# A change to a kernel

A Trainium2 kernel in raw Bass. Each change is traced through the code before it is run; then its result is given, and at the end why.

## The inputs

From the reference program:

~~~python
kernel_name = 'mk_conv_seq_d2_conv_nchw128_r4_8f1e76'
~~~

The reference program's inputs, by name, type and shape:

~~~text
x: float32 [8, 32, 32, 32]
L0_conv_ln1_g: float32 [32]
L0_conv_ln1_b: float32 [32]
L0_conv_scale: float32 [1]
L0_conv_q1: float32 [32, 32, 1, 1]
L0_conv_q3: float32 [32, 32, 3, 3]
L0_conv_k1: float32 [32, 32, 1, 1]
L0_conv_k3: float32 [32, 32, 3, 3]
L0_conv_v1: float32 [32, 32, 1, 1]
L0_conv_v3: float32 [32, 32, 3, 3]
L0_conv_o_w: float32 [32, 32, 1, 1]
L0_conv_ln2_g: float32 [32]
L0_conv_ln2_b: float32 [32]
L0_conv_g1: float32 [64, 32, 1, 1]
L0_conv_g3: float32 [64, 64, 3, 3]
L0_conv_i1: float32 [64, 32, 1, 1]
L0_conv_i3: float32 [64, 64, 3, 3]
L0_conv_r1: float32 [32, 64, 1, 1]
L1_conv_conv1_w: float32 [32, 32, 3, 3]
L1_conv_conv1_b: float32 [32]
L1_conv_conv2_w: float32 [32, 32, 3, 3]
L1_conv_conv2_b: float32 [32]
L1_conv_mask_w: float32 [32, 32, 3, 3]
L1_conv_mask_b: float32 [32]
L1_conv_q_w: float32 [32, 32, 1, 1]
L1_conv_q_b: float32 [32]
L1_conv_k_w: float32 [32, 32, 1, 1]
L1_conv_k_b: float32 [32]
L1_conv_v_w: float32 [32, 32, 1, 1]
L1_conv_v_b: float32 [32]
~~~

## The kernel

This version passes the check below. Parts that the changes do not touch are left out, as marked.

~~~python
from contextlib import ExitStack
import concourse.bass as bass
from concourse import mybir
F32 = mybir.dt.float32
BF16 = mybir.dt.bfloat16
ALU = mybir.AluOpType
ACT = mybir.ActivationFunctionType
AX = mybir.AxisListType
P = 128
B, C, H, W = 8, 32, 32, 32
PAIRS = B // 2
R = P // C
RH = H // R
BLK = RH * W
PW = W + 2
PLANE = (H + 2) * W
D = 4
EC = 64
EPS = 1e-5
SLOPE = 0.2
BANK = 512
TH, TW = 4, 8
KH, KW = TH + 2, TW + 2
KEYS = KH * KW
TA, TB = RH // TH, W // TW
UNITS = 2 * TA * TB
UPB = UNITS // 2
KSLOT = 64
GI_BANKS = (1, 3, 2, 0)
K_EQ, K_HEAD, K_SELJ, K_AVG, K_ID, K_WIN = 0, 32, 160, 164, 292, 420
K_END = K_WIN + UPB * KEYS
V_BC1, V_BC2, V_BM, V_BQ, V_BK, V_BV, V_SCALE, V_LN, V_OW = 0, 1, 2, 3, 4, 5, 6, 7, 7 + 4 * W
V_END = V_OW + D * C
class Signal:
    def __init__(self, sem, per_pair, start):
        self.sem, self.per_pair, self.start = sem, per_pair, start
    def at(self, pair, k):
        assert k or self.start, self.sem
        return pair * self.per_pair + (k + self.start)
    def before(self, pair):
        return self.at(pair, 0)
    def done(self, pair):
        return self.at(pair, self.per_pair)
def build(nc, x, shape_consts, vectors, w1_qkv, w3_qkv, w1_gi, w3_gi, conv_w, l1_qkv, r1_t, out):
    with ExitStack() as ctx:
        def sb(name, shape, dt=F32):
            return ctx.enter_context(nc.sbuf_tensor(name, shape, dt))
        def sem(name):
            return ctx.enter_context(nc.semaphore(name))
# ... lines 50 to 53 left out
        ps = ctx.enter_context(nc.psum_tensor("ps", [P, 8, BANK], F32))
# ... lines 55 to 73 left out
        x_res = sb("x_res", [P, 2, BLK])
        x1 = sb("x1", [P, 2, BLK])
# ... lines 76 to 128 left out
        g_qkt_sb = signal("qkt_in_sbuf", 2)
        g_v4 = signal("v4_in_psum", 1, start=1)
        g_v4_sb = signal("v4_in_sbuf", 1)
        g_gram = signal("gram_in_psum", 1, start=1)
        g_score = signal("score_steps", 11)
# ... lines 134 to 136 left out
        g_x1 = signal("x1_done", 1)
# ... lines 138 to 141 left out
        g_x2 = signal("x2_done", 1, start=1)
# ... lines 143 to 167 left out
        g_o1 = signal("out1_in_sbuf", 1)
        g_res = signal("residual_steps", 2, start=1)
        g_fin = signal("final_steps", 3, start=1)
        g_out = signal("out_stored", 16 * R, start=1)
        block = ctx.enter_context(nc.Block())
        x_dram = x.rearrange("b c (r q) w -> r c b (q w)", r=R)
        out_dram = out.rearrange("b c (r q) w -> r c b (q w)", r=R)
        def alone(engine):
            engine.wait_ge(s_zero, Z_PADS)
        def flat(t):
            return t.rearrange("p i m -> p (i m)")
        def plane(t):
            return t[:, :, :].rearrange("p i (y x) -> p i y x", x=W)
        def shift_copies(copy, src, planes, s, row_blocks):
            cut_left, cut_right = max(1 - s, 0), max(s - 1, 0)
            n = W - cut_left - cut_right
            for r in row_blocks:
                ins = copy(plane(planes)[C * s:C * s + C, :, 1 + RH * r:1 + RH * r + RH, cut_left:cut_left + n],
                           src[C * r:C * r + C, :, :].rearrange("p i (y x) -> p i y x", x=W)
                           [:, :, :, cut_right:cut_right + n])
            return ins
        Z_PADS = 7
        @block.sync
        def _(sp):
            def load(dst, loaded, pair):
                for r in range(R):
                    sp.dma_start(dst[C * r:C * r + C, :, :],
                                 x_dram[r][:, bass.ts(pair, 2), :]).then_inc(loaded.sem, 16)
            load(x_norm, g_xn, 0)
            sp.dma_start(vec[:, :], vectors).then_inc(s_consts, 16)
            sp.dma_start(w1a[:, :], w1_qkv).then_inc(s_w, 16)
            sp.dma_start(w3a[:, :, :, :], w3_qkv).then_inc(s_w, 16)
            sp.dma_start(w1b[:, :], w1_gi).then_inc(s_w, 16)
            sp.dma_start(w3b[:, :, :, :], w3_gi).then_inc(s_w, 16)
            for g in signals:
                if g.start:
                    sp.sem_inc(g.sem, g.start)
            sp.wait_ge(s_zero, Z_PADS)
            load(x_res, g_x, 0)
            def ln1_planes(pair):
                sp.wait_ge(g_v4.sem, g_v4.before(pair))
                sp.wait_ge(g_ln[0].sem, g_ln[0].done(pair))
                for r in range(R):
                    start = (1 + RH * r) * W
                    sp.dma_start(sh_ln1[C:2 * C, :, start:start + BLK], ln1_out[C * r:C * r + C])\
                      .then_inc(planes_by["ln1"]["dma"].sem, 16)
            def store(pair):
                alone(sp)
                sp.wait_ge(g_fin.sem, g_fin.done(pair))
                for r in range(R):
                    sp.dma_start(out_dram[r][:, bass.ts(pair, 2), :], out_s[C * r:C * r + C, :, :])\
                      .then_inc(g_out.sem, 16)
            def load_norm(pair):
                alone(sp)
                sp.wait_ge(g_ln[0].sem, g_ln[0].at(pair - 1, 2))
                load(x_norm, g_xn, pair)
            def load_res(pair):
                alone(sp)
                sp.wait_ge(g_x1.sem, g_x1.done(pair - 1))
                load(x_res, g_x, pair)
            def step(pair, more):
                if more:
                    load_norm(pair + 2)
                    ln1_planes(pair + 2)
                    load_res(pair + 2)
                store(pair)
            ln1_planes(0)
            load_norm(1)
            load_res(1)
            ln1_planes(1)
            with sp.Fori(0, PAIRS - 2) as pair:
                step(pair, True)
            step(PAIRS - 2, False)
            store(PAIRS - 1)
            sp.wait_ge(g_out.sem, g_out.done(PAIRS - 1))
        @block.gpsimd
        def _(pool):
            for t in (sh_ln1, sh_ln2, sh_x2, sh_in, xm):
                nc.gpsimd.memset(t[:], 0.0).then_inc(s_zero, 1)
            nc.gpsimd.memset(neg_half[:, :], -0.5).then_inc(s_zero, 1)
            nc.gpsimd.memset(ones[:, :], 1.0).then_inc(s_zero, 1)
            pool.wait_ge(s_zero, Z_PADS)
            def rstd(n, pair):
                g, rs = g_ln[n], g_rs[n]
                pool.wait_ge(g.sem, g.at(pair, 5))
                nc.gpsimd.tensor_tensor(ln_s[n][:, 3, :], ln_s[n][:, 2, :], neg_half[:, :], ALU.pow)\
                  .then_inc(rs.sem, 1)
            def inorm_rstd(pair):
                pool.wait_ge(g_in.sem, g_in.at(pair, 6))
                nc.gpsimd.tensor_tensor(sts[:, 6, :], sts[:, 4, :], neg_half[:, 0:2], ALU.pow)\
                  .then_inc(g_inr.sem, 1)
            def residual(pair):
                pool.wait_ge(g_xm.sem, g_xm.at(pair, 1))
                pool.wait_ge(g_fin.sem, g_fin.before(pair))
                nc.gpsimd.tensor_tensor(omm[:, :], ones[:, :], msk[:, :], ALU.subtract)\
                  .then_inc(g_res.sem, 1)
                pool.wait_ge(g_o1.sem, g_o1.done(pair))
                pool.wait_ge(g_x2.sem, g_x2.done(pair))
                nc.gpsimd.tensor_tensor(res[:, :], out1[:, :], flat(x2[:, :, :]), ALU.add)\
                  .then_inc(g_res.sem, 1)
            def step(pair, more):
                inorm_rstd(pair)
                if more:
                    rstd(0, pair + 2)
                rstd(1, pair + 1)
                residual(pair)
            rstd(0, 0)
            rstd(1, 0)
            rstd(0, 1)
            with pool.Fori(0, PAIRS - 2) as pair:
                step(pair, True)
            step(PAIRS - 2, False)
            inorm_rstd(PAIRS - 1)
            residual(PAIRS - 1)
        @block.scalar
        def _(act):
            act.dma_start(kc[:, :], shape_consts).then_inc(s_consts, 16)
            act.wait_ge(s_zero_bd, 3)
            act.dma_start(w_conv[0:3 * C, :, :, :], conv_w).then_inc(s_diag, 16)
            for r in range(R):
                act.dma_start(w_bd[C * r:C * r + C, :, C * r:C * r + C], l1_qkv).then_inc(s_diag, 16)
            for h in range(2):
                act.dma_start(w_r1[EC * h:EC * h + EC, h, :], r1_t).then_inc(s_diag, 16)
            def squares(n, pair):
                g, sq = g_ln[n], g_sq[n]
                act.wait_ge(g.sem, g.at(pair, 2))
                nc.scalar.activation(ln_q[n][:, :, :], ln_c[n][:, :, :], ACT.Square).then_inc(sq.sem, 1)
            def act_copy(o, i):
                return nc.scalar.activation(o, i, ACT.Copy)
            def planes(name, src, dst, src_ready, reader, pair):
                act.wait_ge(src_ready.sem, src_ready.done(pair))
                act.wait_ge(reader.sem, reader.before(pair))
                if name != "ln1":
                    shift_copies(act_copy, src, dst, 1, (R - 1,))
                shift_copies(act_copy, src, dst, 2, range(R)).then_inc(planes_by[name]["act"].sem, 1)
            def qk_t_evac(pair, i):
                act.wait_ge(g_qkt.sem, g_qkt.at(pair, i + 1))
                act.wait_ge(g_gram.sem, g_gram.before(pair))
                nc.scalar.activation(qk_t[:, i, :], ps[:, i, :], ACT.Copy).then_inc(g_qkt_sb.sem, 1)
            def v4_evac(pair):
                act.wait_ge(g_v4.sem, g_v4.done(pair))
                act.wait_ge(g_y.sem, g_y.before(pair))
                nc.scalar.activation(v4[:, :, :].rearrange("p i m -> p (i m)"), ps[:, 2, :], ACT.Copy)\
                  .then_inc(g_v4_sb.sem, 1)
            def load_exp_table():
                nc.scalar.activation(table_in[:, :], vec[:, V_SCALE:V_SCALE + 1], ACT.Exp)
            def head_exp(pair):
                act.wait_ge(g_score.sem, g_score.at(pair, 5))
                nc.scalar.activation(sm[:, 2, :], sm[:, 1, :], ACT.Exp).then_inc(g_pexp.sem, 1)
            def gelu(pair, n):
                act.wait_ge(g_i.sem, g_i.at(pair, n + 1))
                act.wait_ge(g_gi.sem, g_gi.before(pair))
                nc.scalar.activation(gate[EC:P, n, :], ps[0:EC, GI_BANKS[n], :], ACT.Gelu).then_inc(g_gelu.sem, 1)
            def conv1_evac(pair):
                act.wait_ge(g_c1.sem, g_c1.done(pair))
                act.wait_ge(g_act.sem, g_act.before(pair))
                nc.scalar.activation(hc[:, :, :].rearrange("p i m -> p (i m)"), ps[:, 4, :], ACT.Identity,
                                     bias=vec[:, V_BC1:V_BC1 + 1]).then_inc(g_c1_sb.sem, 1)
# ... lines 326 to 337 left out
            def q_evac(pair):
                act.wait_ge(g_q.sem, g_q.done(pair))
                act.wait_ge(g_s.sem, g_s.before(pair))
                for r in range(R // 2):
                    rows = slice(C * r, C * r + C)
                    nc.scalar.activation(q_bd[rows, :, r, :],
                                         ps[rows, 4, :].rearrange("p (u m) -> p u m", u=UNITS), ACT.Identity,
                                         bias=vec[rows, V_BQ:V_BQ + 1]).then_inc(g_q_sb.sem, 1)
# ... lines 346 to 361 left out
            def window_exp(pair):
                act.wait_ge(g_sm.sem, g_sm.at(pair, 2))
                nc.scalar.activation(prob[:, :, 0:KEYS], prob[:, :, 0:KEYS], ACT.Exp).then_inc(g_we.sem, 1)
# ... lines 365 to 374 left out
            act.wait_ge(s_wready, 8)
            def ln1_planes(pair):
                planes("ln1", ln1_out, sh_ln1, g_ln[0], g_v4, pair)
            def ln2_planes(pair):
                planes("ln2", ln2_out, sh_ln2, g_ln[1], g_i, pair)
            def x2_planes(pair):
                planes("x2", x2, sh_x2, g_x2, g_c1, pair)
            def in_planes(pair):
                planes("in", act_in, sh_in, g_lr, g_c2, pair)
            def step(pair, more):
                load_exp_table()
                qk_t_evac(pair + 1, 0)
                conv1_evac(pair)
                qk_t_evac(pair + 1, 1)
                head_exp(pair + 1)
                v4_evac(pair + 1)
                in_planes(pair)
                if more:
                    squares(0, pair + 2)
                tanh_mask(pair)
                q_evac(pair)
                squares(1, pair + 1)
                k_evac(pair)
                out1_evac(pair)
                key_windows(pair)
                ln2_planes(pair + 1)
                window_exp(pair)
                gelu(pair + 1, 0)
                gelu(pair + 1, 1)
                probs_t(pair)
                if more:
                    ln1_planes(pair + 2)
                gelu(pair + 1, 2)
                gelu(pair + 1, 3)
                x2_planes(pair + 1)
            squares(0, 0)
            ln1_planes(0)
            qk_t_evac(0, 0)
            qk_t_evac(0, 1)
            v4_evac(0)
            head_exp(0)
            squares(1, 0)
            ln2_planes(0)
            gelu(0, 0)
            gelu(0, 1)
            squares(0, 1)
            gelu(0, 2)
            gelu(0, 3)
            x2_planes(0)
            ln1_planes(1)
            with act.Fori(0, PAIRS - 2) as pair:
                step(pair, True)
            step(PAIRS - 2, False)
            last = PAIRS - 1
            conv1_evac(last)
            in_planes(last)
            tanh_mask(last)
            out1_evac(last)
            q_evac(last)
            k_evac(last)
            key_windows(last)
            window_exp(last)
            probs_t(last)
        @block.vector
        def _(dve):
# ... lines 440 to 464 left out
            def ln_center(n, src, pair):
# ... lines 466 to 472 left out
                nc.vector.tensor_tensor(ln_d[n][:, :, :], ln_c[n][:, :, :], ln_per_col(2 * n), ALU.mult).then_inc(g.sem, 1)
            def ln_var(n, pair):
                g, sq = g_ln[n], g_sq[n]
                dve.wait_ge(sq.sem, sq.done(pair))
                nc.vector.reduce_sum(ln_s[n][:, 1, :], ln_q[n][:, :, :], AX.X).then_inc(g.sem, 1)
                dve.wait_ge(g.sem, g.at(pair, 4))
                nc.vector.tensor_scalar(ln_s[n][:, 2, :], ln_s[n][:, 1, :], 1.0 / W, EPS, ALU.mult, ALU.add)\
                  .then_inc(g.sem, 1)
# ... lines 481 to 492 left out
            def planes(name, src, dst, src_ready, reader, pair):
                dve.wait_ge(src_ready.sem, src_ready.done(pair))
                dve.wait_ge(reader.sem, reader.before(pair))
                if name == "ln1":
                    shift_copies(nc.vector.tensor_copy, src, dst, 3, range(R))
                else:
                    shift_copies(nc.vector.tensor_copy, src, dst, 1, range(R - 1))
                shift_copies(nc.vector.tensor_copy, src, dst, 0, range(R)).then_inc(planes_by[name]["dve"].sem, 1)
            def ln1_center(pair):
                dve.wait_ge(g_xn.sem, g_xn.done(pair))
                ln_center(0, x_norm[:, :, :], pair)
            def ln1_apply(pair):
                ln_apply(0, ln1_out, "ln1", pair)
                planes("ln1", ln1_out, sh_ln1, g_ln[0], g_v4, pair)
            sm3 = [sm[:, k, :].rearrange("p (i e) -> p i e", e=D) for k in range(3)]
            def per_image(col):
                return sm[:, 3, col:col + 2].unsqueeze(2).broadcast_to([P, 2, D])
            def head_scores(pair):
                g = g_score
                dve.wait_ge(g_gram.sem, g_gram.done(pair))
                eq = kc[:, K_EQ:K_EQ + C].unsqueeze(1).broadcast_to([P, 2 * D, C])
                nc.vector.tensor_tensor(sc_m[:, :, :], ps[:, 3, 0:2 * P].rearrange("p (e c) -> p e c", c=C),
                                        eq, ALU.mult).then_inc(g.sem, 1)
                dve.wait_ge(g.sem, g.at(pair, 1))
                nc.vector.reduce_sum(sc_d[:, :], sc_m[:, :, :], AX.X).then_inc(g.sem, 1)
            def head_max(pair):
                g = g_score
                dve.wait_ge(g_rep.sem, g_rep.done(pair))
                nc.vector.tensor_scalar(sm[:, 0, :], ps[:, 3, 2 * P:2 * P + 2 * D], inv_scale[:, 0:1], None,
                                        ALU.mult).then_inc(g.sem, 1)
                dve.wait_ge(g.sem, g.at(pair, 3))
                nc.vector.reduce_max(sm[:, 3, 0:2], sm3[0], AX.X).then_inc(g.sem, 1)
                dve.wait_ge(g.sem, g.at(pair, 4))
                nc.vector.tensor_tensor(sm3[1], sm3[0], per_image(0), ALU.subtract).then_inc(g.sem, 1)
            def head_mix(pair):
                g = g_score
                dve.wait_ge(g_pexp.sem, g_pexp.done(pair))
# ... lines 530 to 543 left out
                dve.wait_ge(g.sem, g.at(pair, 10))
                sel = kc[:, K_SELJ:K_SELJ + R].unsqueeze(2).broadcast_to([P, R, C])
                for i in range(2):
                    mul = nc.vector.tensor_tensor(mix[:, i, :, :], sel,
                                                  mix_s[:, i, :].unsqueeze(1).broadcast_to([P, R, C]), ALU.mult)
                mul.then_inc(g.sem, 1)
            def ln2_center(pair):
                dve.wait_ge(g_y.sem, g_y.done(pair))
                dve.wait_ge(g_x.sem, g_x.done(pair))
                nc.vector.tensor_tensor(flat(x1[:, :, :]), ps[:, 0, :], flat(x_res[:, :, :]), ALU.add)\
                  .then_inc(g_x1.sem, 1)
                dve.wait_ge(g_x1.sem, g_x1.done(pair))
                ln_center(1, x1[:, :, :], pair)
            def ln2_apply(pair):
                ln_apply(1, ln2_out, "ln2", pair)
                planes("ln2", ln2_out, sh_ln2, g_ln[1], g_i, pair)
            def gated(pair, n):
                dve.wait_ge(g_gelu.sem, g_gelu.at(pair, n + 1))
                dve.wait_ge(g_r1.sem, g_r1.before(pair))
                nc.vector.tensor_tensor(gi[EC * (n % 2):EC * (n % 2) + EC, n // 2, :], ps[EC:P, GI_BANKS[n], :],
                                        gate[EC:P, n, :], ALU.mult).then_inc(g_gi.sem, 1)
            def x2_sum(pair):
                dve.wait_ge(g_r1.sem, g_r1.done(pair))
                dve.wait_ge(g_res.sem, g_res.before(pair))
                planes_read("x2", pair)
                nc.vector.tensor_tensor(flat(x2[:, :, :]), ps[:, 1, :], flat(x1[:, :, :]),
                                        ALU.add)\
                  .then_inc(g_x2.sem, 1)
            def inorm(pair):
                g = g_in
                dve.wait_ge(g_c1_sb.sem, g_c1_sb.done(pair))
                dve.wait_ge(g_avg.sem, g_avg.before(pair))
                for i in range(2):
                    ins = nc.vector.bn_stats(st6[:, i, :], hc[:, i, :])
                ins.then_inc(g.sem, 1)
                dve.wait_ge(g.sem, g.at(pair, 1))
                nc.vector.memset(sts[:, 3, :], 0.0)
                for i in range(2):
                    ins = nc.vector.bn_aggr(st[:, i, :], st6[:, i, :])
                ins.then_inc(g.sem, 1)
            def inorm_mean(pair):
                g = g_in
                dve.wait_ge(g_avg.sem, g_avg.at(pair, 1))
                nc.vector.tensor_copy(sts[:, 0, :], ps[:, 5, 0:2]).then_inc(g.sem, 1)
                dve.wait_ge(g.sem, g.at(pair, 3))
                nc.vector.tensor_tensor(sts[:, 1, :], st[:, :, 0], sts[:, 0, :], ALU.subtract).then_inc(g.sem, 1)
                dve.wait_ge(g.sem, g.at(pair, 4))
                for i in range(2):
                    ins = nc.vector.scalar_tensor_tensor(
                        out=sts[:, 2, i:i + 1], in0=sts[:, 1, i:i + 1], scalar=sts[:, 1, i:i + 1],
                        in1=st[:, i, 1:2], op0=ALU.mult, op1=ALU.add)
                ins.then_inc(g.sem, 1)
            def inorm_var(pair):
                g = g_in
                dve.wait_ge(g_avg.sem, g_avg.at(pair, 2))
                nc.vector.tensor_scalar(sts[:, 4, :], ps[:, 5, 2:4], EPS, None, ALU.add).then_inc(g.sem, 1)
                dve.wait_ge(g_inr.sem, g_inr.done(pair))
                dve.wait_ge(g_lr.sem, g_lr.before(pair))
# ... lines 602 to 613 left out
            def masked(pair):
                dve.wait_ge(g_th.sem, g_th.done(pair))
                nc.vector.tensor_scalar(msk[:, :], th[:, :], 0.5, 0.5, ALU.mult, ALU.add).then_inc(g_xm.sem, 1)
                dve.wait_ge(g_xm.sem, g_xm.at(pair, 1))
                dve.wait_ge(g_v.sem, g_v.before(pair))
                nc.vector.tensor_tensor(xm[:, :, 1:1 + RH, 1:1 + W],
                                        msk[:, :].rearrange("p (i y x) -> p i y x", i=2, x=W),
                                        act_in[:, :, :].rearrange("p i (y x) -> p i y x", x=W), ALU.mult).then_inc(g_xm.sem, 1)
                dve.wait_ge(g_xm.sem, g_xm.at(pair, 2))
                for r in range(R - 1):
                    nc.vector.tensor_copy(xm[C * r + C:C * r + 2 * C, :, 0, :], xm[C * r:C * r + C, :, RH, :])
                    ins = nc.vector.tensor_copy(xm[C * r:C * r + C, :, RH + 1, :],
                                                xm[C * r + C:C * r + 2 * C, :, 1, :])
                ins.then_inc(g_halo.sem, 1)
            def q_evac(pair):
                dve.wait_ge(g_q.sem, g_q.done(pair))
                dve.wait_ge(g_s.sem, g_s.before(pair))
                for r in range(R // 2, R):
                    rows = slice(C * r, C * r + C)
                    nc.vector.tensor_scalar(q_bd[rows, :, r, :],
                                            ps[rows, 4, :].rearrange("p (u m) -> p u m", u=UNITS),
                                            vec[rows, V_BQ:V_BQ + 1], None, ALU.add).then_inc(g_q_sb.sem, 1)
            def v_evac(pair):
                dve.wait_ge(g_v.sem, g_v.done(pair))
                dve.wait_ge(g_pv.sem, g_pv.before(pair))
                for h in range(2):
                    nc.vector.tensor_copy(v_t[:, 4 * h:4 * h + 4, :].rearrange("p u m -> p (u m)"),
                                          ps[:, (7, 4)[h], :]).then_inc(g_v_sb.sem, 1)
            def window_softmax(pair):
                g = g_sm
                sims = ps[:, 5:7, 0:UPB * KEYS].rearrange("p b (u k) -> p b u k", k=KEYS)
                pr4 = prob[:, :, 0:KEYS].rearrange("p (b u) k -> p b u k", b=2)
                dve.wait_ge(g_s.sem, g_s.done(pair))
                dve.wait_ge(g_t.sem, g_t.before(pair))
                nc.vector.reduce_max(wsm[:, 0, :].rearrange("p (b u) -> p b u", b=2), sims, AX.X)\
                  .then_inc(g.sem, 1)
                dve.wait_ge(g.sem, g.at(pair, 1))
                nc.vector.tensor_tensor(pr4, sims, wsm[:, 0, :].rearrange("p (b u) -> p b u", b=2)
                                        .unsqueeze(3).broadcast_to([P, 2, UPB, KEYS]), ALU.subtract)\
                  .then_inc(g.sem, 1)
            def window_probs(pair):
                g = g_sm
                dve.wait_ge(g_we.sem, g_we.done(pair))
                nc.vector.reduce_sum(wsm[:, 1, :], prob[:, :, 0:KEYS], AX.X).then_inc(g.sem, 1)
                dve.wait_ge(g.sem, g.at(pair, 3))
                nc.vector.reciprocal(wsm[:, 2, :], wsm[:, 1, :]).then_inc(g.sem, 1)
                dve.wait_ge(g.sem, g.at(pair, 4))
                nc.vector.tensor_tensor(prob[:, :, 0:KEYS], prob[:, :, 0:KEYS], wsm[:, 2, :].unsqueeze(2)
                                        .broadcast_to([P, UNITS, KEYS]), ALU.mult)\
                  .then_inc(g.sem, 1)
            def final(pair):
                g = g_fin
                dve.wait_ge(g_pv.sem, g_pv.done(pair))
                dve.wait_ge(g_o1.sem, g_o1.done(pair))
                nc.vector.scalar_tensor_tensor(out=dif[:, :], in0=ps[:, 5, :], scalar=vec[:, V_BV:V_BV + 1],
                                               in1=out1[:, :], op0=ALU.add, op1=ALU.subtract).then_inc(g.sem, 1)
                dve.wait_ge(g.sem, g.at(pair, 1))
                dve.wait_ge(g_res.sem, g_res.done(pair))
                nc.vector.tensor_tensor(dif[:, :], dif[:, :], omm[:, :], ALU.mult).then_inc(g.sem, 1)
                dve.wait_ge(g.sem, g.at(pair, 2))
                dve.wait_ge(g_out.sem, g_out.before(pair))
                nc.vector.tensor_tensor(flat(out_s[:, :, :]), dif[:, :], res[:, :], ALU.add).then_inc(g.sem, 1)
            def x2_all(pair):
                x2_sum(pair)
                planes("x2", x2, sh_x2, g_x2, g_c1, pair)
            def lrelu_all(pair):
                lrelu(pair)
                planes("in", act_in, sh_in, g_lr, g_c2, pair)
            def step(pair, more):
                inorm(pair)
                inorm_mean(pair)
                head_scores(pair + 1)
                inorm_var(pair)
                head_max(pair + 1)
                lrelu_all(pair)
                head_mix(pair + 1)
                if more:
                    ln1_center(pair + 2)
                    ln_var(0, pair + 2)
                masked(pair)
                ln2_center(pair + 1)
                q_evac(pair)
                ln_var(1, pair + 1)
                ln2_apply(pair + 1)
                window_softmax(pair)
                v_evac(pair)
                window_probs(pair)
                if more:
                    ln1_apply(pair + 2)
                gated(pair + 1, 0)
                gated(pair + 1, 1)
                gated(pair + 1, 2)
                gated(pair + 1, 3)
                x2_all(pair + 1)
                final(pair)
            ln1_center(0)
            ln_var(0, 0)
            ln1_apply(0)
            head_scores(0)
            head_max(0)
            head_mix(0)
            ln2_center(0)
            ln_var(1, 0)
            ln2_apply(0)
            gated(0, 0)
            gated(0, 1)
            ln1_center(1)
            ln_var(0, 1)
            gated(0, 2)
            gated(0, 3)
            x2_all(0)
            ln1_apply(1)
            with dve.Fori(0, PAIRS - 2) as pair:
                step(pair, True)
            step(PAIRS - 2, False)
            last = PAIRS - 1
            inorm(last)
            inorm_mean(last)
            inorm_var(last)
            lrelu_all(last)
            masked(last)
            q_evac(last)
            v_evac(last)
            window_softmax(last)
            window_probs(last)
            final(last)
        @block.tensor
        def _(pe):
            pe.wait_ge(s_w, 64)
            pe.wait_ge(s_zero_bd, 4)
            for d in range(2):
                for m in range(2):
                    for s in range(3):
                        at, q = 3 * C * (2 * d + m), C * (s + d)
                        nc.tensor.matmul(ps[q:q + C, 0, at:at + 3 * C], w1a[:, C * m:C * m + C],
                                         w3a[:, s, m, :], start=True, stop=True)
            for s in range(3):
                mm = nc.tensor.matmul(ps[C * s:C * s + C, 2, 0:3 * C], w1a[:, 2 * C:3 * C], w3a[:, s, 2, :],
                                      start=True, stop=True)
            mm.then_inc(s_fold, 1)
            for m in range(2):
                for s in range(3):
                    mm = nc.tensor.matmul(ps[C * s:C * s + C, 1, 3 * EC * m:3 * EC * m + 3 * EC],
                                          w1b[:, C * m:C * m + C], w3b[:, s, m, :], start=True, stop=True)
            mm.then_inc(s_fold, 1)
            pe.wait_ge(s_wready, 8)
            pe.wait_ge(s_diag, 16 * (1 + R + 2))
            pe.wait_ge(s_consts, 32)
            def block_conv(planes, bank, weight):
                for dy in range(3):
                    for r in range(R):
                        mm = nc.tensor.matmul(ps[C * r:C * r + C, bank, :], weight(dy),
                                              plane(planes)[:, :, RH * r + dy:RH * r + dy + RH, 0:W],
                                              start=(dy == 0), stop=(dy == 2))
                return mm
            def planes_ready(name, pair):
                for g in planes_by[name].values():
                    pe.wait_ge(g.sem, g.done(pair))
            def qk(pair, i):
                planes_ready("ln1", pair)
                if i == 1:
                    pe.wait_ge(g_x2.sem, g_x2.before(pair))
                for h in range(2):
                    for d in range(0, D, 2):
                        to = ps[:, i, 2 * P * h:2 * P * h + 2 * P]\
                            .rearrange("p (m d c) -> p d m c", m=2, d=D)[:, d:d + 2, :, :]
                        for dy in range(3):
                            at = W * (H // 2 * h + dy) + d
                            mm = nc.tensor.matmul(to, sh_ln1[:, i, at:at + D * P - D + 1:D],
                                                  w_qk[:, dy, :, :, :].rearrange("p d m c -> p (d m c)"),
                                                  start=(dy == 0), stop=(dy == 2), skip_group_check=True)
                mm.then_inc(g_qkt.sem, 1)
            def v_by_head(pair):
                xs = plane(sh_ln1)
                for dy in range(3):
                    for d in range(D):
                        mm = nc.tensor.matmul(ps[C * d:C * d + C, 2, :], w_v[:, dy, :],
                                              xs[:, :, dy:dy + H, d:d + W - D + 1:D],
                                              start=(dy == 0), stop=(dy == 2))
                mm.then_inc(g_v4.sem, 1)
            def gram(pair):
                for i in range(2):
                    pe.wait_ge(g_qkt_sb.sem, g_qkt_sb.at(pair, i + 1))
                    t = qk_t[:, i, :].rearrange("p (h m k) -> p h m k", h=2, m=2)
                    for h in range(2):
                        mm = nc.tensor.matmul(ps[:, 3, P * i:P * i + P], t[:, h, 1, :], t[:, h, 0, :],
                                              start=(h == 0), stop=(h == 1))
                mm.then_inc(g_gram.sem, 1)
            def by_head(pair):
                pe.wait_ge(g_score.sem, g_score.at(pair, 2))
                nc.tensor.matmul(ps[:, 3, 2 * P:2 * P + 2 * D], kc[:, K_HEAD:K_HEAD + P], sc_d[:, :],
                                 start=True, stop=True).then_inc(g_rep.sem, 1)
            def attn_out(pair):
                pe.wait_ge(g_score.sem, g_score.done(pair))
                pe.wait_ge(g_v4_sb.sem, g_v4_sb.done(pair))
                for i in range(2):
                    mm = nc.tensor.matmul(ps[:, 0, BLK * i:BLK * i + BLK],
                                          mix[:, i, :, :].rearrange("p j o -> p (j o)"), v4[:, i, :],
                                          start=True, stop=True)
                mm.then_inc(g_y.sem, 1)
            def gate_info(pair, i):
                xs = plane(sh_ln2)
                planes_ready("ln2", pair)
                pe.wait_ge(g_x1.sem, g_x1.done(pair))
                for h in range(2):
                    for dy in range(3):
                        y = H // 2 * h + dy
                        mm = nc.tensor.matmul(ps[:, GI_BANKS[2 * i + h], :],
                                              w_gi[:, dy, :, :].rearrange("p m o -> p (m o)"),
                                              xs[:, i, y:y + H // 2, 0:W], start=(dy == 0), stop=(dy == 2))
                    mm.then_inc(g_i.sem, 1)
            def reduce_1(pair):
                pe.wait_ge(g_gi.sem, g_gi.done(pair))
                for r in range(R):
                    mm = nc.tensor.matmul(ps[C * r:C * r + C, 1, :], w_r1[:, r // 2, :],
                                          gi[:, :, BLK * (r % 2):BLK * (r % 2) + BLK], start=True, stop=True)
                mm.then_inc(g_r1.sem, 1)
            def conv1(pair):
                planes_ready("x2", pair)
                pe.wait_ge(g_t_sb.sem, g_t_sb.before(pair))
                block_conv(sh_x2, 4, lambda dy: w_conv[:, 0, dy, :]).then_inc(g_c1.sem, 1)
            def average_mean(pair):
                avg = kc[:, K_AVG:K_AVG + P]
                pe.wait_ge(g_in.sem, g_in.at(pair, 2))
                pe.wait_ge(g_fin.sem, g_fin.before(pair))
                nc.tensor.matmul(ps[:, 5, 0:2], avg, st[:, :, 0], start=True, stop=True).then_inc(g_avg.sem, 1)
            def average_var(pair):
                avg = kc[:, K_AVG:K_AVG + P]
                pe.wait_ge(g_in.sem, g_in.at(pair, 5))
                nc.tensor.matmul(ps[:, 5, 2:4], avg, sts[:, 2, :], start=True, stop=True).then_inc(g_avg.sem, 1)
            def mask_conv(pair):
                planes_ready("in", pair)
                block_conv(sh_in, 6, lambda dy: w_conv[:, 2, dy, :]).then_inc(g_mk.sem, 1)
            def conv2(pair):
                block_conv(sh_in, 7, lambda dy: w_conv[:, 1, dy, :]).then_inc(g_c2.sem, 1)
            def window_q(pair):
                pe.wait_ge(g_xm.sem, g_xm.done(pair))
                for ia in range(2 * TA):
                    i, a = ia // TA, ia % TA
                    rhs = xm[:, i, 1 + TH * a:1 + TH * a + TH, 1:1 + W]\
                        .rearrange("p y (b x) -> p b y x", x=TW)
                    mm = nc.tensor.matmul(ps[:, 4, P * ia:P * ia + P], w_bd[:, 0, :], rhs, start=True, stop=True)
                mm.then_inc(g_q.sem, 1)
            def window_k(pair):
                pe.wait_ge(g_halo.sem, g_halo.done(pair))
                pe.wait_ge(g_in.sem, g_in.at(pair, 6))
                pe.wait_ge(g_th.sem, g_th.done(pair))
                for i in range(2):
                    mm = nc.tensor.matmul(ps[:, 5 + i, 0:(RH + 2) * PW], w_bd[:, 1, :],
                                          xm[:, i, :, :].rearrange("p y x -> p (y x)"), start=True, stop=True)
                mm.then_inc(g_k.sem, 1)
            def window_v(pair):
                pe.wait_ge(g_o1.sem, g_o1.done(pair))
                pe.wait_ge(g_q_sb.sem, g_q_sb.done(pair))
                pe.wait_ge(g_xw.sem, g_xw.done(pair))
                for u in range(UNITS):
                    half, t = u % 2, u // 2
                    mm = nc.tensor.matmul(ps[KSLOT * half:KSLOT * half + KEYS, (7, 4)[t // 4],
                                             P * (t % 4):P * (t % 4) + P],
                                          xw[:, u, :], w_bd[:, 2, :], start=True, stop=True)
                mm.then_inc(g_v.sem, 1)
            def window_scores(pair):
                pe.wait_ge(g_q_sb.sem, g_q_sb.done(pair))
                pe.wait_ge(g_k_sb.sem, g_k_sb.done(pair))
                for bank in range(2):
                    nc.tensor.matmul(ps[:, 5 + bank, 0:UPB * KEYS], ident_bf[:, :], win_bf[:, :],
                                     start=True, stop=False, skip_group_check=True)
                for r in range(0, R, 2):
                    rows = slice(C * r, C * r + 2 * C)
                    for u in range(UNITS):
                        i, a, b = u // (TA * TB), u // TB % TA, u % TB
                        at = KEYS * (u % UPB)
                        mm = nc.tensor.matmul(ps[rows, 5 + u // UPB, at:at + KEYS],
                                              q_bd[:, u, r:r + 2, :].rearrange("p r m -> p (r m)"),
                                              k_h[:, i, TH * a:TH * a + KH, TW * b:TW * b + KW],
                                              start=False, stop=(u % UPB == UPB - 1), skip_group_check=True)
                mm.then_inc(g_s.sem, 1)
            def probs_transposed(pair):
                pe.wait_ge(g_sm.sem, g_sm.done(pair))
                pe.wait_ge(g_v_sb.sem, g_v_sb.done(pair))
                for t in range(UNITS // 2):
                    mm = nc.tensor.transpose(ps[:, (7, 4)[t // 4], P * (t % 4):P * (t % 4) + P],
                                             prob[:, 2 * t:2 * t + 2, :].rearrange("p u k -> p (u k)"),
                                             kc[:, K_ID:K_ID + P])
                    if t % 4 == 3:
                        mm.then_inc(g_t.sem, 1)
            def window_out(pair):
                alone(pe)
                pe.wait_ge(g_t_sb.sem, g_t_sb.done(pair))
                for r in range(R):
                    o = ps[C * r:C * r + C, 5, :].rearrange("p (i a y b x) -> p i a b y x", i=2, a=TA, b=TB, x=TW)
                    for t in range(UNITS // 2):
                        i, a, b = t // (TA * TB // 2), t // (TB // 2) % TA, 2 * (t % (TB // 2))
                        mm = nc.tensor.matmul(o[:, i, a, b:b + 2, :, :], v_t[:, t, C * r:C * r + C],
                                              p_t[:, R * t + r, :, :].rearrange("p h m -> p (h m)"),
                                              start=True, stop=True)
                mm.then_inc(g_pv.sem, 1)
            def step(pair, more):
                qk(pair + 1, 0)
                conv1(pair)
                qk(pair + 1, 1)
                average_mean(pair)
                gram(pair + 1)
                average_var(pair)
                by_head(pair + 1)
                v_by_head(pair + 1)
                mask_conv(pair)
                attn_out(pair + 1)
                conv2(pair)
                window_q(pair)
                window_k(pair)
                window_scores(pair)
                window_v(pair)
                gate_info(pair + 1, 0)
                probs_transposed(pair)
                gate_info(pair + 1, 1)
                window_out(pair)
                reduce_1(pair + 1)
            qk(0, 0)
            qk(0, 1)
            v_by_head(0)
            gram(0)
            by_head(0)
            attn_out(0)
            gate_info(0, 0)
            gate_info(0, 1)
            reduce_1(0)
            with pe.Fori(0, PAIRS - 2) as pair:
                step(pair, True)
            step(PAIRS - 2, False)
            last = PAIRS - 1
            conv1(last)
            average_mean(last)
            average_var(last)
            mask_conv(last)
            conv2(last)
            window_q(last)
            window_k(last)
            window_v(last)
            window_scores(last)
            probs_transposed(last)
            window_out(last)
def shape_constants():
    import numpy as np
    p = np.arange(P)
    c = np.zeros((P, K_END), np.float32)
    c[:, K_EQ:K_EQ + C] = p[:, None] % C == np.arange(C)
    c[:, K_HEAD:K_HEAD + P] = (p[:, None] // C == p // C) & (p[:, None] % C // D == p % C // D)
    c[:, K_SELJ:K_SELJ + R] = p[:, None] % D == np.arange(R)
# ... lines 963 to 967 left out
    c[:, K_WIN:K_END] = np.tile(np.where(near, 0.0, -1e30), (1, UPB))
    return c
def kernel(**inputs):
    import numpy as np
# ... lines 972 to 976 left out
    def by_partition(v):
        return np.tile(v.reshape(C, 1), (R, 1))
    def spread_row(v):
        return np.tile(v.reshape(1, -1), (P, 1))
# ... lines 981 to 983 left out
    o_rows = np.tile(np.repeat(o_rows.reshape(C // D, D * C), D, axis=0), (R, 1))
# ... lines 985 to 1003 left out
    for name, v in arrays.items():
        v = np.ascontiguousarray(v)
        feed[f"in_{name}"] = v
        args.append(nc.dram_tensor(f"in_{name}", v.shape, mybir.dt.from_np(v.dtype), kind="ExternalInput").ap())
    args.append(nc.dram_tensor("out_x", (B, C, H, W), F32, kind="ExternalOutput").ap())
# ... lines 1009 to 1011 left out
~~~

## The check

Each version is built for the chip and then run in the instruction-level simulator with its race detector on. The run must end, and the outputs must be finite and agree with the reference within bounds. A version can fail by a data race, a semaphore race, a deadlock, NaN or inf, wrong values, a read of memory that it has not written, or a refusal by the build. The simulator fills memory that was never written with NaN and refuses most reads of bytes that still belong to an earlier tile. The race detector takes semaphore waits and drains, with what follows from them, as order. Queue order serves between TensorE's matmuls and transposes, except in the row-tile case below; on another engine it does not order a compute instruction's write after an earlier compute instruction's read, whatever the distance. It also counts as data races, when nothing orders them, two engines on one PSUM bank and 32-partition quadrant, reads included; two matmuls from different row tiles of one tiling mode into one bank and quadrant; and two Pool instructions in which different Q7 cores both read or both write the same 16 partitions, the cores being counted from each operand's start partition. A wait on an engine's compute instruction covers its earlier compute instructions. Most reads of SBUF or PSUM bytes last written under another tensor's name are refused, padding included.

## Change 1, to the kernel above

~~~diff
--- before.py
+++ after.py
@@ -174,6 +174,8 @@
         out_dram = out.rearrange("b c (r q) w -> r c b (q w)", r=R)
         def alone(engine):
             engine.wait_ge(s_zero, Z_PADS)
+        def is_first(pair):
+            return isinstance(pair, int) and pair == 0
         def flat(t):
             return t.rearrange("p i m -> p (i m)")
         def plane(t):
@@ -225,21 +227,27 @@
                 alone(sp)
                 sp.wait_ge(g_x1.sem, g_x1.done(pair - 1))
                 load(x_res, g_x, pair)
-            def step(pair, more):
-                if more:
-                    load_norm(pair + 2)
-                    ln1_planes(pair + 2)
+            def step(pair, front, norm):
+                if norm:
+                    load_norm(pair + 3)
+                if front:
                     load_res(pair + 2)
+                if norm:
+                    ln1_planes(pair + 3)
                 store(pair)
             ln1_planes(0)
             load_norm(1)
+            ln1_planes(1)
             load_res(1)
-            ln1_planes(1)
-            with sp.Fori(0, PAIRS - 2) as pair:
-                step(pair, True)
-            step(PAIRS - 2, False)
-            store(PAIRS - 1)
-            sp.wait_ge(g_out.sem, g_out.done(PAIRS - 1))
+            load_norm(2)
+            ln1_planes(2)
+            with sp.Fori(0, PAIRS - 3) as pair:
+                step(pair, True, True)
+            step(PAIRS - 3, True, False)
+            step(PAIRS - 2, False, False)
+            last = PAIRS - 1
+            store(last)
+            sp.wait_ge(g_out.sem, g_out.done(last))
         @block.gpsimd
         def _(pool):
             for t in (sh_ln1, sh_ln2, sh_x2, sh_in, xm):
@@ -265,20 +273,23 @@
                 pool.wait_ge(g_x2.sem, g_x2.done(pair))
                 nc.gpsimd.tensor_tensor(res[:, :], out1[:, :], flat(x2[:, :, :]), ALU.add)\
                   .then_inc(g_res.sem, 1)
-            def step(pair, more):
+            def step(pair, front, norm):
+                rstd(1, pair + 1)
                 inorm_rstd(pair)
-                if more:
-                    rstd(0, pair + 2)
-                rstd(1, pair + 1)
                 residual(pair)
+                if norm:
+                    rstd(0, pair + 3)
             rstd(0, 0)
+            rstd(0, 1)
             rstd(1, 0)
-            rstd(0, 1)
-            with pool.Fori(0, PAIRS - 2) as pair:
-                step(pair, True)
-            step(PAIRS - 2, False)
-            inorm_rstd(PAIRS - 1)
-            residual(PAIRS - 1)
+            rstd(0, 2)
+            with pool.Fori(0, PAIRS - 3) as pair:
+                step(pair, True, True)
+            step(PAIRS - 3, True, False)
+            step(PAIRS - 2, False, False)
+            last = PAIRS - 1
+            inorm_rstd(last)
+            residual(last)
         @block.scalar
         def _(act):
             act.dma_start(kc[:, :], shape_consts).then_inc(s_consts, 16)
@@ -381,50 +392,59 @@
                 planes("x2", x2, sh_x2, g_x2, g_c1, pair)
             def in_planes(pair):
                 planes("in", act_in, sh_in, g_lr, g_c2, pair)
-            def step(pair, more):
+            def step(pair, front, norm):
                 load_exp_table()
-                qk_t_evac(pair + 1, 0)
+                squares(1, pair + 1)
+                if front:
+                    qk_t_evac(pair + 2, 0)
                 conv1_evac(pair)
-                qk_t_evac(pair + 1, 1)
-                head_exp(pair + 1)
-                v4_evac(pair + 1)
+                if front:
+                    qk_t_evac(pair + 2, 1)
+                    head_exp(pair + 2)
+                    v4_evac(pair + 2)
                 in_planes(pair)
-                if more:
-                    squares(0, pair + 2)
+                ln2_planes(pair + 1)
                 tanh_mask(pair)
                 q_evac(pair)
-                squares(1, pair + 1)
                 k_evac(pair)
                 out1_evac(pair)
                 key_windows(pair)
-                ln2_planes(pair + 1)
+                if norm:
+                    squares(0, pair + 3)
                 window_exp(pair)
                 gelu(pair + 1, 0)
                 gelu(pair + 1, 1)
                 probs_t(pair)
-                if more:
-                    ln1_planes(pair + 2)
                 gelu(pair + 1, 2)
                 gelu(pair + 1, 3)
+                if norm:
+                    ln1_planes(pair + 3)
                 x2_planes(pair + 1)
             squares(0, 0)
             ln1_planes(0)
+            squares(0, 1)
             qk_t_evac(0, 0)
             qk_t_evac(0, 1)
             v4_evac(0)
             head_exp(0)
             squares(1, 0)
+            ln1_planes(1)
             ln2_planes(0)
+            qk_t_evac(1, 0)
+            qk_t_evac(1, 1)
+            v4_evac(1)
+            head_exp(1)
+            squares(0, 2)
             gelu(0, 0)
             gelu(0, 1)
-            squares(0, 1)
             gelu(0, 2)
             gelu(0, 3)
             x2_planes(0)
-            ln1_planes(1)
-            with act.Fori(0, PAIRS - 2) as pair:
-                step(pair, True)
-            step(PAIRS - 2, False)
+            ln1_planes(2)
+            with act.Fori(0, PAIRS - 3) as pair:
+                step(pair, True, True)
+            step(PAIRS - 3, True, False)
+            step(PAIRS - 2, False, False)
             last = PAIRS - 1
             conv1_evac(last)
             in_planes(last)
@@ -550,7 +570,7 @@
             def ln2_center(pair):
                 dve.wait_ge(g_y.sem, g_y.done(pair))
                 dve.wait_ge(g_x.sem, g_x.done(pair))
-                nc.vector.tensor_tensor(flat(x1[:, :, :]), ps[:, 0, :], flat(x_res[:, :, :]), ALU.add)\
+                nc.vector.tensor_tensor(flat(x1[:, :, :]), ps[:, 3, :], flat(x_res[:, :, :]), ALU.add)\
                   .then_inc(g_x1.sem, 1)
                 dve.wait_ge(g_x1.sem, g_x1.done(pair))
                 ln_center(1, x1[:, :, :], pair)
@@ -679,29 +699,32 @@
             def lrelu_all(pair):
                 lrelu(pair)
                 planes("in", act_in, sh_in, g_lr, g_c2, pair)
-            def step(pair, more):
+            def step(pair, front, norm):
+                ln2_center(pair + 1)
+                ln_var(1, pair + 1)
                 inorm(pair)
                 inorm_mean(pair)
-                head_scores(pair + 1)
+                if front:
+                    head_scores(pair + 2)
                 inorm_var(pair)
-                head_max(pair + 1)
+                if front:
+                    head_max(pair + 2)
                 lrelu_all(pair)
-                head_mix(pair + 1)
-                if more:
-                    ln1_center(pair + 2)
-                    ln_var(0, pair + 2)
+                if front:
+                    head_mix(pair + 2)
+                ln2_apply(pair + 1)
                 masked(pair)
-                ln2_center(pair + 1)
                 q_evac(pair)
-                ln_var(1, pair + 1)
-                ln2_apply(pair + 1)
+                if norm:
+                    ln1_center(pair + 3)
+                    ln_var(0, pair + 3)
                 window_softmax(pair)
                 v_evac(pair)
                 window_probs(pair)
-                if more:
-                    ln1_apply(pair + 2)
                 gated(pair + 1, 0)
                 gated(pair + 1, 1)
+                if norm:
+                    ln1_apply(pair + 3)
                 gated(pair + 1, 2)
                 gated(pair + 1, 3)
                 x2_all(pair + 1)
@@ -709,23 +732,30 @@
             ln1_center(0)
             ln_var(0, 0)
             ln1_apply(0)
+            ln1_center(1)
+            ln_var(0, 1)
             head_scores(0)
             head_max(0)
             head_mix(0)
             ln2_center(0)
             ln_var(1, 0)
+            ln1_apply(1)
             ln2_apply(0)
+            head_scores(1)
+            head_max(1)
+            head_mix(1)
+            ln1_center(2)
+            ln_var(0, 2)
             gated(0, 0)
             gated(0, 1)
-            ln1_center(1)
-            ln_var(0, 1)
             gated(0, 2)
             gated(0, 3)
             x2_all(0)
-            ln1_apply(1)
-            with dve.Fori(0, PAIRS - 2) as pair:
-                step(pair, True)
-            step(PAIRS - 2, False)
+            ln1_apply(2)
+            with dve.Fori(0, PAIRS - 3) as pair:
+                step(pair, True, True)
+            step(PAIRS - 3, True, False)
+            step(PAIRS - 2, False, False)
             last = PAIRS - 1
             inorm(last)
             inorm_mean(last)
@@ -733,8 +763,8 @@
             lrelu_all(last)
             masked(last)
             q_evac(last)
+            window_softmax(last)
             v_evac(last)
-            window_softmax(last)
             window_probs(last)
             final(last)
         @block.tensor
@@ -771,8 +801,8 @@
                     pe.wait_ge(g.sem, g.done(pair))
             def qk(pair, i):
                 planes_ready("ln1", pair)
-                if i == 1:
-                    pe.wait_ge(g_x2.sem, g_x2.before(pair))
+                if i == 1 and not is_first(pair):
+                    pe.wait_ge(g_x2.sem, g_x2.before(pair - 1))
                 for h in range(2):
                     for d in range(0, D, 2):
                         to = ps[:, i, 2 * P * h:2 * P * h + 2 * P]\
@@ -792,6 +822,8 @@
                                               start=(dy == 0), stop=(dy == 2))
                 mm.then_inc(g_v4.sem, 1)
             def gram(pair):
+                if not is_first(pair):
+                    pe.wait_ge(g_x1.sem, g_x1.done(pair - 1))
                 for i in range(2):
                     pe.wait_ge(g_qkt_sb.sem, g_qkt_sb.at(pair, i + 1))
                     t = qk_t[:, i, :].rearrange("p (h m k) -> p h m k", h=2, m=2)
@@ -807,10 +839,14 @@
                 pe.wait_ge(g_score.sem, g_score.done(pair))
                 pe.wait_ge(g_v4_sb.sem, g_v4_sb.done(pair))
                 for i in range(2):
-                    mm = nc.tensor.matmul(ps[:, 0, BLK * i:BLK * i + BLK],
+                    mm = nc.tensor.matmul(ps[:, 3, BLK * i:BLK * i + BLK],
                                           mix[:, i, :, :].rearrange("p j o -> p (j o)"), v4[:, i, :],
                                           start=True, stop=True)
                 mm.then_inc(g_y.sem, 1)
+            def front_read(pair):
+                pe.wait_ge(g_qkt_sb.sem, g_qkt_sb.done(pair))
+                pe.wait_ge(g_v4_sb.sem, g_v4_sb.done(pair))
+                pe.wait_ge(g_score.sem, g_score.at(pair, 3))
             def gate_info(pair, i):
                 xs = plane(sh_ln2)
                 planes_ready("ln2", pair)
@@ -908,25 +944,30 @@
                                               p_t[:, R * t + r, :, :].rearrange("p h m -> p (h m)"),
                                               start=True, stop=True)
                 mm.then_inc(g_pv.sem, 1)
-            def step(pair, more):
-                qk(pair + 1, 0)
+            def step(pair, front, norm):
+                attn_out(pair + 1)
+                if front:
+                    qk(pair + 2, 0)
                 conv1(pair)
-                qk(pair + 1, 1)
+                if front:
+                    qk(pair + 2, 1)
                 average_mean(pair)
-                gram(pair + 1)
+                if front:
+                    gram(pair + 2)
                 average_var(pair)
-                by_head(pair + 1)
-                v_by_head(pair + 1)
+                if front:
+                    by_head(pair + 2)
+                    v_by_head(pair + 2)
+                    front_read(pair + 2)
+                gate_info(pair + 1, 0)
                 mask_conv(pair)
-                attn_out(pair + 1)
                 conv2(pair)
                 window_q(pair)
                 window_k(pair)
                 window_scores(pair)
                 window_v(pair)
-                gate_info(pair + 1, 0)
+                gate_info(pair + 1, 1)
                 probs_transposed(pair)
-                gate_info(pair + 1, 1)
                 window_out(pair)
                 reduce_1(pair + 1)
             qk(0, 0)
@@ -935,12 +976,19 @@
             gram(0)
             by_head(0)
             attn_out(0)
+            qk(1, 0)
+            qk(1, 1)
+            v_by_head(1)
+            gram(1)
+            by_head(1)
+            front_read(1)
             gate_info(0, 0)
             gate_info(0, 1)
             reduce_1(0)
-            with pe.Fori(0, PAIRS - 2) as pair:
-                step(pair, True)
-            step(PAIRS - 2, False)
+            with pe.Fori(0, PAIRS - 3) as pair:
+                step(pair, True, True)
+            step(PAIRS - 3, True, False)
+            step(PAIRS - 2, False, False)
             last = PAIRS - 1
             conv1(last)
             average_mean(last)
@@ -949,8 +997,8 @@
             conv2(last)
             window_q(last)
             window_k(last)
+            window_scores(last)
             window_v(last)
-            window_scores(last)
             probs_transposed(last)
             window_out(last)
 def shape_constants():
~~~

### Trace

1. Hunks in order.
- `is_first`: a Python helper, true only for the int 0.
- SP: the layer-norm-1 front runs three pairs ahead (`load_norm(pair + 3)`, `ln1_planes(pair + 3)`), with `load_res(pair + 2)` between. Touches x_norm, x_res, sh_ln1.
- Pool: reordered `rstd`, `inorm_rstd`, `residual`.
- ACT: `squares(1)` moves to the step's head, head attention runs for pair+2, `ln2_planes` is earlier, `ln1_planes(pair + 3)` later.
- DVE: `ln2_center` reads bank 3 instead of 0; the step is reordered; the epilogue swaps `window_softmax` and `v_evac`.
- PE: `qk(.,1)` waits on g_x2 one pair earlier; `gram` waits on g_x1; `attn_out` writes bank 3; `front_read` is new; the step is reordered; the epilogue puts scores before `window_v`.
- Loops become `Fori(0, PAIRS - 3)`. PAIRS = 4, so there is one trip (pair 0), then steps 1 and 2 with ints.

2. Bank 3, the main new use. Its writers on PE are gram (cols 0–255), by_head (256–263), attn_out (all 512) and gate_info n=1. Could attn_out(pair+1) overwrite live data? It waits `g_score.done`, which follows head_max's read. The older gate_info(pair) contents are read by gelu and gated; `reduce_1(pair)` waits `g_gi.done(pair)` before attn_out on PE, and each gated waits for its gelu. In the prologue attn_out(0) follows head_mix(0). These reads are ordered.

3. Does gram(pair+2) overwrite attn_out(pair+1) before `ln2_center` reads it? `pe.wait_ge(g_x1.sem, g_x1.done(pair - 1))` for gram(2) is g_x1.done(1), incremented by the very add that reads `ps[:, 3, :]`. gram(1) in the prologue waits g_x1.done(0). Then gate_info(pair+1,0) writes bank 3 after head_max(pair+2): `front_read` waits `g_score.at(pair, 3)`, the increment on head_max's PSUM read; head_scores' read is step 1. With front false (step 2), bank 3 holds attn_out(3), and gate_info itself waits `g_x1.done(3)`.

4. Banks 0, 1, 2. qk(pair+2,0) writes bank 0 after gate_info(pair,1), whose readers are covered by `g_gi.done(pair)`; attn_out no longer uses bank 0. qk(pair+2,1) writes bank 1 after reduce_1(pair), read by x2_sum(pair): `g_x2.before(pair - 1)` for qk(2,1) is before(1) = done(0), exactly that reader. For qk(1,1) it is before(0), already met by the start increment; the previous bank-1 content is qk(0,1), whose evacuation gram(0) awaited. v_by_head(1) writes bank 2 after attn_out(0) waited on v4_sb(0).
 gate_info(pair+1) then reuses 1, 2 and 0 after `front_read` waits on both qk_t evacuations and v4. In step 2, gate_info(3,0) writes bank 1 after conv1(2) waited on the x2 planes, which follow x2_sum(2). No collision remains here.

5. Single buffers one pair deeper. v4: evac(2) waits `g_y.before(2)`, attn_out(1), first in PE's step 0. qk_t: evac(1,0) waits gram(0). mix: head_mix is partly left out, but DVE waits `g_y.done(pair+1)` in ln2_center before head_mix(pair+2), and `g_y.done(0)` before head_mix(1). sh_ln1: planes(2) waits v_by_head(1), planes(3) waits v_by_head(2); all qk reads of that pair precede that v_by_head on PE.

6. x1 is a single buffer, and ln2_center(pair+1) now opens the step. Is x2_sum(pair)'s read ordered before the overwrite? After x2_sum, `planes("x2", ...)` on DVE waits `g_x2.done(pair)`, so the read has finished.
 ln_* buffers: ln_c and ln_s are indexed by n, and the old step also interleaved n=0 with n=1. ln1_center(k+1) always follows ln1_apply(k), whose planes wait `g_ln[0].done(k)`. The left-out ln_apply lines are not judged.

7. DMA reuse. load_norm(2) waits `g_ln[0].at(1, 2)`, load_norm(3) at(2,2). load_res(2) waits g_x1.done(1). x_res(3) is loaded in SP's step 1, read by DVE in step 2. ln1_planes(1) raises the dma count only after v_by_head(0), which follows PE's wait for pair 0, so the increments of two pairs cannot meet one wait. Semaphore counts stay clean.

8. Deadlock, prologue. DVE ln_var(0,1) needs ACT squares(0,1), placed after ln1_planes(0), which needs ln1_apply(0): done. Pool order 0/0, 0/1, 1/0, 0/2 equals DVE's ln_var order. SP ln1_planes(1) awaits ln1_apply(1), after ln2_center(0), whose x_res(0) was issued first. PE's qk(1) needs those planes; ACT ln1_planes(1) follows squares(1,0), and DVE has ln_var(1,0) before ln1_apply(1). The second head chain (qk_t, v4, head_exp) completes before ln1_center(2); load_norm(2) needs only g_x1.done(0) and ln1 at(1,2) and ln1_planes(1). ACT has v4_evac(1) before head_exp(1). It proceeds.

9. Deadlock, trip 0. PE attn_out(1) → DVE ln2_center(1) → ACT squares(1,1) → ln_var(1,1). PE qk(2,0) → ACT evac → conv1(0) → conv1_evac → inorm(0) → average_mean(0) → inorm_mean → gram(2), average_var(0), head_scores(2), by_head(2). ACT has head_exp(2) before v4_evac(2); head_exp needs head_max(2), which follows inorm_var(0), which needs Pool inorm_rstd(0) after rstd(1,1): available. So front_read(2) clears.
 gate_info(1,0) needs ln2 planes(1): ACT has in_planes(0) first, DVE lrelu, head_mix(2), ln2_apply(1); none needs mask_conv(0), which comes later on PE. Then tanh_mask, masked, q/k evac.

10. Rest of the trip. DVE ln_var(0,3) waits ACT squares(0,3) after key_windows(0); window_softmax(0) follows and window_exp is after squares. window_v needs out1_evac and key_windows, both ACT-earlier. gate_info(1,1) gives gelu 2; probs_t(0) precedes it and needs transposes after window_probs. DVE ln1_apply(3) needs Pool rstd(0,3), after residual(0), which needs masked(0), out1(0), x2(0): all earlier. reduce_1(1) waits gated(1,3), which waits gelu 3. No cycle. Steps 1 and 2 only drop calls, symmetrically on every engine.

11. Epilogue. PE scores(3) then window_v(3); DVE window_softmax(3) then v_evac(3), after q_evac. ACT finishes q, k and key_windows before window_exp. Bank 4 is rewritten by window_v only after `g_q_sb.done`; banks 5 and 6 are unaffected. The orders agree.

12. `is_first(pair + 2)` in the loop returns False, as wanted; `at` never sees k = 0 on a startless signal in the new waits. Operand shapes are unchanged: `[P, 512]` in one bank, and DVE still has one PSUM input.

13. Weighing: no fault found. The riskiest access is bank 3 shared by gram, attn_out and gate_info, closed by `pe.wait_ge(g_x1.sem, g_x1.done(pair - 1))` and front_read's `g_score.at(pair, 3)`. What remains uncertain is hidden waits in head_mix, ln_apply and key_windows. The forecast is a pass.

Verdict before the run: it passes the check (chance of passing: 82 in 100).

### Result

The version passed the check.

## Why change 1 passed

A near version deadlocked:

~~~text
DeadlockException: Deadlock detected!
simulate(): machine quiescent with 9 timeline(s) still parked — deadlock:
  Core 0: DVE waits for ACT, ACT waits for DVE.
  The program has branches, so an instruction said to be still to come may never run.
  Core 0: DVE is stuck at I-985 (TensorReduce, kernel.py:497): ln1_squares (Sem111) is 3 and must be >= 4. ACT I-418 (Activation, kernel.py:305) would add 1, but comes 6 instructions after I-410, where ACT is stuck.
[cut]
~~~

From that version to this one:

~~~diff
--- before.py
+++ after.py
@@ -410,9 +410,9 @@
                 out1_evac(pair)
                 key_windows(pair)
+                if norm:
+                    squares(0, pair + 3)
                 window_exp(pair)
                 gelu(pair + 1, 0)
                 gelu(pair + 1, 1)
-                if norm:
-                    squares(0, pair + 3)
                 probs_t(pair)
                 gelu(pair + 1, 2)
~~~

The place that could most easily have broken is the handoff between ACT and DVE in the middle of the step. DVE runs `ln_var(0, pair + 3)` before `window_softmax(pair)`. `ln_var` starts with `dve.wait_ge(sq.sem, sq.done(pair))`, so DVE cannot reach the softmax until ACT has run `squares(0, pair + 3)`. ACT's `window_exp(pair)` in turn waits `g_sm.at(pair, 2)`, whose second increment is the subtraction in `window_softmax`.

The passing version puts `squares(0, pair + 3)` before `window_exp(pair)`, so ACT supplies the square first and the chain runs one way.

The near version puts it after `window_exp` and two `gelu` calls. Its message shows DVE at a TensorReduce with `ln1_squares` at 3 and needing 4. Pairs 0, 1 and 2 have been squared, so this is pair 3, in the single loop trip. ACT's I-418 would add the fourth but comes 6 instructions after I-410. The message does not print I-410's wait; it is likely `window_exp(0)` waiting for the softmax that DVE has not reached.

The deciding rule comes from the code's waits and each engine's program order, and the message confirms the cycle. The moved banks are ordered separately, by the `g_x1` wait in `gram` and by `front_read`.

On a chip. No chip run of this version is shown, and a pass in the simulator leaves that open.

The trace in hindsight. Step 10 decided it: "window_softmax(0) follows and window_exp is after squares" is exactly the order that the near version reverses. Steps 2 to 4 close the bank 3 and bank reuse risks with waits that are in the code. Steps 5 and 6 touch `head_mix` and `ln_apply`, and steps 9 to 11 pass through `lrelu`, `tanh_mask`, `key_windows`, `out1_evac`, `k_evac` and `probs_t`, all wholly or partly left out. The pass settles for the simulator the doubt about hidden waits that step 13 left open.

To carry over. When a software pipeline is deepened and calls move within a step, pair each wait with the call that feeds it, and check that no engine places the feeding call behind a wait that the waiting engine meets only later, as with `squares` and `window_exp` here.
